# A change to a kernel

A Trainium2 kernel in raw Bass. Each change is traced through the code before it is run; then its result is given, and at the end why.

## The inputs

From the reference program:

~~~python
kernel_name = 'mk_xattn_seq_d4_seqx_r4_67b0c2'
~~~

The reference program's inputs, by name, type and shape:

~~~text
x: float32 [32, 128, 1024]
ctx_4096: float32 [32, 128, 1024]
mask_Bx1x4096_ff1: float32 [32, 1, 1024]
L0_xattn_W_in: float32 [384, 128]
L0_xattn_b_in: float32 [384]
L0_xattn_W_out: float32 [128, 128]
L0_xattn_b_out: float32 [128]
L1_xattn_W_in: float32 [384, 128]
L1_xattn_b_in: float32 [384]
L1_xattn_W_out: float32 [128, 128]
L1_xattn_b_out: float32 [128]
L2_xattn_W1: float32 [6, 6]
L2_xattn_g1: float32 [6]
L2_xattn_b1: float32 [6]
L2_xattn_W2: float32 [3, 6]
L2_xattn_g2: float32 [3]
L2_xattn_b2: float32 [3]
L2_xattn_W3: float32 [1, 3]
L2_xattn_g3: float32 [1]
L2_xattn_b3: float32 [1]
L3_xattn_W_in: float32 [384, 128]
L3_xattn_b_in: float32 [384]
L3_xattn_W_out: float32 [128, 128]
L3_xattn_b_out: float32 [128]
~~~

## The kernel

This version passes the check below. Parts that the changes do not touch are left out, as marked.

~~~python
from contextlib import ExitStack
import numpy as np
import concourse.bass as bass
from concourse import mybir
F32 = mybir.dt.float32
BF16 = mybir.dt.bfloat16
U16 = mybir.dt.uint16
ALU = mybir.AluOpType
ACT = mybir.ActivationFunctionType
AX = mybir.AxisListType
N, C, T = 32, 128, 1024
H, DH, CHUNK = 8, 16, 64
NT = T // 128
K, KP = 30, 32
ROUNDS = KP // 8
EPS = 1e-5
TINY = 1e-20
NEG_BIG = -3.0e38
LAYERS = 3
BPB = 4
BODY = N // BPB
BPD = 2
BODY_D = N // BPD
PAIRS = T // (2 * CHUNK)
# ... lines 25 to 27 left out
SPAN = STEPS // TILES
HALF = T // 2
# ... lines 30 to 33 left out
PARTS = [("q", 0), ("q", 1), ("k", 0), ("k", 1), ("v", 0), ("v", 1)]
# ... lines 35 to 38 left out
def projections_at(s):
    if s == 0:
        return [(what, 0, h) for what, h in PARTS]
    w, part = (s + len(PARTS)) // PAIRS, (s + len(PARTS)) % PAIRS
# ... lines 43 to 53 left out
USE = {u: n for n, u in enumerate(USES)}
NUSE = len(USES)
assert NUSE % 2 == 0
def flat(ap):
    return ap.rearrange("p a b -> p (a b)")
START = 1
# ... lines 60 to 62 left out
def attention_and_neighbours(nc, dram, keep):
    per_dv = [0]
    with ExitStack() as es:
        def sb(name, shape, dt=F32):
            return es.enter_context(nc.sbuf_tensor(name, shape, dt))
        def ps(name, shape, dt=F32):
            return es.enter_context(nc.psum_tensor(name, shape, dt))
        counts = []
        def sem(name):
            counts.append(es.enter_context(nc.semaphore(name)))
            return counts[-1]
        ident = sb("ident", [128, 128])
# ... lines 75 to 83 left out
        pow_half = sb("pow_half", [128, 1])
# ... lines 85 to 90 left out
        rest = sb("rest", [128, T])
# ... lines 92 to 105 left out
        stats = sb("stats", [128, 2, 6])
        moments = sb("moments", [128, 2, 2])
        rstd = sb("rstd", [128, 2, 3])
        dist = sb("dist", [128, 2, T])
        top8 = sb("top8", [128, ROUNDS, 8])
        nbr = sb("nbr", [128, BPB, NT, KP], U16)
# ... lines 112 to 116 left out
        consts_in = sem("consts_in")
# ... lines 118 to 134 left out
        normed = sem("normed")
# ... lines 136 to 141 left out
        moments_ready = sem("moments_ready")
        pool_ln = sem("pool_ln")
        rstd_ready = sem("rstd_ready")
# ... lines 145 to 151 left out
        passed = sem("passed")
        CONSTS = [(ident, dram["ident"]), (head_mask, dram["head_mask"]), (pick3, dram["pick3"]), (ones3, dram["ones3"]),
# ... lines 154 to 271 left out
        def _(act):
            act.wait_ge(consts_in, START + 16 * NCONST)
            act.wait_ge(zeroed, START + 2)
            with act.Fori(0, BODY) as i:
# ... lines 276 to 279 left out
                for s in ORDER:
# ... lines 281 to 294 left out
                    for name, pw, h in projections_at(s):
                        done = max(PAIRS * (pw - 1), 0)
                        if name != "v":
# ... lines 298 to 300 left out
                            dst, n = (q_t, 0) if name == "q" else (k_t, 1)
                            act.activation(dst[:, pw % 2, h * HALF:(h + 1) * HALF], bank, ACT.Identity, bias=b_in[:, pw % LAYERS, n:n + 1]).then_inc(free, 1)
                        else:
                            act.wait_ge(pv_ready, START + i * STEPS + done)
                            bank, free = produced((name, pw, h))
                            for e in range(2):
                                src = bank[64 * e:64 * e + 64, :].rearrange("p (m d) -> p m d", d=DH)
                                dst = v_b[64 * e:64 * e + 64, pw % 2, 8 * h:8 * h + 8, :].rearrange("p m (g e d) -> p (m g) e d", g=4, e=2)[:, :, e, :]
                                last = act.activation(dst, src, ACT.Identity)
                            last.then_inc(free, 1)
                    if s < STEPS and s % SPAN == 0:
# ... lines 312 to 314 left out
                        act.activation(dist[:, tt % 2, :], flat(PD[:, :, :]), ACT.Identity, scale=2.0,
                                       bias=xcol[:, u, tt % NT:tt % NT + 1]).then_inc(pd_copied, 1)
                    if s < STEPS:
# ... lines 318 to 320 left out
                        for g in range(8):
                            last = act.activation(prob[:, s % 4, g * CHUNK:(g + 1) * CHUNK], SC[:, s % 2, g * CHUNK:(g + 1) * CHUNK], ACT.Exp,
                                                  bias=row_max[:, s % 2, g:g + 1], accum_out=row_sum[:, s % 2, g:g + 1])
# ... lines 324 to 330 left out
                    if 0 <= r < STEPS:
                        act.wait_ge(pv_ready, START + i * STEPS + r + 1)
                        if r % 4 == 0:
                            before = USE[("y", (r // 4 - 2) // 2, r // 4 % 2)] + 1 if r // 4 >= 2 else 0
                            act.wait_ge(pj_ready, START + i * NUSE + before)
                        act.activation(o_t[:, (r // 4) % 2, (r % 4) * 128:(r % 4 + 1) * 128], OP[:, r % 2, :], ACT.Identity,
                                       bias=b_in[:, (r // PAIRS) % LAYERS, 2:3]).then_inc(o_ready, 1)
# ... lines 338 to 355 left out
        def _(pool):
# ... lines 357 to 360 left out
            with pool.Fori(0, BODY) as i:
                split = 0
                lnstep = 0
                for s in ORDER:
                    for ub in squares_at(s):
# ... lines 366 to 372 left out
                        def then(ins):
                            nonlocal split
                            split += 1
                            ins.then_inc(pool_split, 1)
                            pool.wait_ge(pool_split, START + i * SPLITS + split)
                            alone(pool)
# ... lines 379 to 403 left out
                    if 0 <= r < STEPS and r % 4 == 3 and (r // PAIRS) % LAYERS < 2:
# ... lines 405 to 410 left out
                        half = slice(h * HALF, (h + 1) * HALF)
# ... lines 412 to 427 left out
        def _(dve):
            dve.sem_inc(masked, BPB)
            dve.wait_ge(consts_in, START + 16 * NCONST)
            with dve.Fori(0, BODY) as i:
                def link(ins, plain=False):
                    per_dv[0] += 1
                    ins.then_inc(dve_step, 1)
                    dve.wait_ge(dve_step, START + i * DVE_STEPS + per_dv[0])
                    if plain:
                        alone(dve)
                for s in ORDER:
# ... lines 439 to 444 left out
                    if 0 <= r < STEPS:
                        dve.wait_ge(exped, START + i * STEPS + r + 1)
                        dve.wait_ge(normed, START + i * STEPS + max(r - 1, 0))
                        dve.reciprocal(row_rec[:, r % 2, :], row_sum[:, r % 2, :]).then_inc(recip_ready, 1)
                    r = s - LAG_Y
                    if 0 <= r < STEPS and r % 4 == 3:
# ... lines 451 to 458 left out
                        half = slice(h * HALF, (h + 1) * HALF)
                        dve.scalar_tensor_tensor(y_b[:, jj, half], PJ[:, n % 2, :], b_out[:, jj:jj + 1], mask[:, uu, half],
                                                 ALU.add, ALU.mult).then_inc(pj_free[n % 2], 1)
                        if jj == LAYERS - 1 and h == 1:
                            copied(dve, i, ("y", ww, 0))
                            copied(dve, i, ("y", ww, 1))
                            dve.sem_inc(masked, 1)
# ... lines 466 to 470 left out
                    if 0 <= r < STEPS and r % PAIRS == PAIRS - 1 and (r // PAIRS) % LAYERS < 2:
# ... lines 472 to 475 left out
                        dve.bn_aggr(moments[:, jj, :], stats[:, :, :]).then_inc(moments_ready, 1)
                    if 1 <= s <= STEPS:
                        tt, part = (s - 1) // SPAN, (s - 1) % SPAN
# ... lines 479 to 482 left out
                        for k in ((0, 1), (2,), (3,))[part]:
# ... lines 484 to 487 left out
                            else:
                                dve.max_index(nbr[:, uu, t, k * 8:(k + 1) * 8], top8[:, k, :], dist[:, tt % 2, :]).then_inc(topped, 1)
                        if part == SPAN - 1 and t == NT - 1:
                            dve.wait_ge(topped, START + i * TILES + tt + 1)
                            link(dve.tensor_copy(keep["nbr"][:, bass.ds(i * BPB + uu, 1), :],
                                            nbr[:, uu:uu + 1, :, :].rearrange("p u t k -> p u (t k)")))
# ... lines 494 to 498 left out
DEEP = 3
SPLIT_K = 21
NF = NT * K
def spherical_features(nc, dram, keep):
    with ExitStack() as es:
        def sb(name, shape, dt=F32):
            return es.enter_context(nc.sbuf_tensor(name, shape, dt))
        def ps(name, shape, dt=F32):
            return es.enter_context(nc.psum_tensor(name, shape, dt))
        counts = []
        def sem(name):
            counts.append(es.enter_context(nc.semaphore(name)))
            return counts[-1]
# ... lines 512 to 525 left out
        oh_a = sb("oh_a", [128, DEEP, 512], BF16)
# ... lines 527 to 541 left out
        at = sb("at", [128, 2, NF])
# ... lines 543 to 546 left out
        G = ps("G", [128, 2, 2, 512])
        consts_in = sem("b_consts_in")
# ... lines 549 to 556 left out
        oh_ready = sem("oh_ready")
# ... lines 558 to 564 left out
        at_ready = sem("at_ready")
        dstep = sem("b_dstep")
        passed = sem("b_passed")
# ... lines 568 to 570 left out
        def _(sp):
            sp.dma_start(ident_b[:, :], dram["ident_b"]).then_inc(consts_in, 16)
            sp.dma_start(pick_k[:, :, :], dram["pick_k"]).then_inc(consts_in, 16)
            sp.dma_start(iota8[:, :], dram["iota8"]).then_inc(consts_in, 16)
            sp.wait_ge(consts_in, START + 16 * NCONST)
        @block.gpsimd
        def _(pool):
            start_counts(pool, counts)
            with pool.Fori(0, N) as i:
                n = 0
                def then(ins):
                    nonlocal n
                    n += 1
                    ins.then_inc(table_step, 1)
                    pool.wait_ge(table_step, START + i * 4 + n)
                    pool.sem_inc(passed, 1)
                pool.wait_ge(own_ready, START + i + 1)
                pool.wait_ge(fetched, START + i * NT * QUADS)
                pool.sem_inc(passed, 1)
                src = own[:, :, :].rearrange("p t c -> p (t c)")
# ... lines 591 to 596 left out
        def _(pe):
            pe.wait_ge(consts_in, START + 16 * NCONST)
            with pe.Fori(0, N) as i:
# ... lines 600 to 606 left out
                for x in range(NT * QUADS + DEEP - 1):
                    if x < NT * QUADS:
                        t, q = x // QUADS, x % QUADS
                        pe.wait_ge(oh_ready, START + i * NT * QUADS + max(x - DEEP + 1, 0))
# ... lines 611 to 615 left out
                    if x >= 0:
# ... lines 617 to 619 left out
                        pe.wait_ge(oh_ready, START + i * NT * QUADS + x + 1)
                        for k in range(q * KQ, min(q * KQ + KQ, K)):
                            half, at_k = (0, k) if k < SPLIT_K else (1, k - SPLIT_K)
# ... lines 623 to 627 left out
        def _(act):
            def features(f, stage):
# ... lines 630 to 638 left out
                if stage == 2:
                    act.wait_ge(ratio_ready, START + f + 1)
                    act.activation(at[:, :, :], ratio[:, :, :], ACT.Arctan).then_inc(at_ready, 1)
            def one_hots(i, f):
# ... lines 643 to 645 left out
                act.activation(rows[0:32, :], LT[:, :], ACT.Identity).then_inc(lt_copied, 1)
                for x in range(NT * QUADS):
# ... lines 648 to 650 left out
                    act.activation(oh_a[:, x % DEEP, 0:cols], BC[:, x % DEEP, 0:cols], ACT.Relu, scale=-1.0, bias=1.0).then_inc(oh_ready, 1)
# ... lines 652 to 659 left out
        def _(dve):
            dve.memset(rows[96:98, :], 1.0)
            dve.wait_ge(consts_in, START + 16 * NCONST)
            n, base = 0, 0
            def link(ins):
                nonlocal n
                n += 1
                ins.then_inc(dstep, 1)
                dve.wait_ge(dstep, START + base + n)
            def features(f, stage):
# ... lines 670 to 676 left out
                if stage == 1:
# ... lines 678 to 681 left out
                    dve.tensor_tensor(xx[:, :, :], xx[:, :, :], degen[:, :, :], ALU.add).then_inc(yx_ready, 1)
# ... lines 683 to 690 left out
                if stage == 3:
                    dve.wait_ge(at_ready, START + f + 1)
# ... lines 693 to 700 left out
                    link(dve.tensor_tensor(keep["sph"][:, 1:3, bass.ds(f, 1), :], at[:, :, :].unsqueeze(2), turn[:, :, :].unsqueeze(2), ALU.mult))
            def gather(i, f):
# ... lines 703 to 710 left out
                dve.tensor_copy(own[:, :, :].rearrange("p t c -> p (t c)"), keep["pts"][:, bass.ds(i, 1), :].rearrange("p u k -> p (u k)")).then_inc(own_ready, 1)
# ... lines 712 to 717 left out
                dve.sem_inc(rows_ready, 1)
                if f is not None:
                    features(f, 0)
                for t in range(NT):
                    dve.wait_ge(fetched, START + (i * NT + t + 1) * QUADS)
                    for half, k0, k1 in ((0, 0, SPLIT_K), (1, SPLIT_K, K)):
                        src = G[:, t % 2, half, 0:(k1 - k0) * 24].rearrange("p (k b c) -> p k b c", b=8, c=3)
                        dst = cand[:, t % 2, k0 * 24:k1 * 24].rearrange("p (k b c) -> p k b c", b=8, c=3)
# ... lines 726 to 749 left out
M_ALL = float(N * T * K)
COLS = N * NF
PIECES = 8
# ... lines 753 to 758 left out
def batch_norms(nc, dram, keep):
    S = keep["sph"][:, :, :, :].rearrange("p c n k -> p c (n k)")
    att = keep["sph"][:, :, :, :].rearrange("p c n k -> p (c n k)")[:, COLS:COLS + N * NT * KP].rearrange("p (m k) -> p m k", k=KP)
    with ExitStack() as es:
        def sb(name, shape, dt=F32):
            return es.enter_context(nc.sbuf_tensor(name, shape, dt))
        def ps(name, shape, dt=F32):
            return es.enter_context(nc.psum_tensor(name, shape, dt))
        def sem(name):
            return es.enter_context(nc.semaphore(name))
# ... lines 769 to 774 left out
        minus_half = sb("minus_half", [128, 6])
        part = sb("part", [128, 6, PIECES])
# ... lines 777 to 794 left out
        top = sb("top", [128, N * NT])
# ... lines 796 to 808 left out
        def wait(eng, name):
            eng.wait_ge(serial, SERIAL.index(name) + 1)
        def mark(ins):
            ins.then_inc(serial, 1)
# ... lines 813 to 817 left out
        def _(sp):
            for dst, name in small:
                sp.dma_start(dst, dram[name].broadcast_to([128, dst.shape[1]])).then_inc(par_in, 16)
            sp.wait_ge(par_in, 16 * len(small))
        @block.tensor
        def _(pe):
            for before, name, cols in (("sum1", "all1", 3), ("sum_sq1", "all_sq1", 6), ("sum2", "all2", 3), ("sum_sq2", "all_sq2", 3),
                                       ("sum3", "all3", 1), ("sum_sq3", "all_sq3", 1)):
                wait(pe, before)
                mark(pe.matmul(SUM[:, 0:cols], ones[:, :], partial[:, 0:cols], start=True, stop=True))
        @block.gpsimd
        def _(pool):
            pool.memset(minus_half[:, :], -0.5).then_inc(plink, 1)
            pool.wait_ge(plink, 1)
            n = 1
            for name in ("1", "2", "3"):
                wait(pool, "var" + name)
                pool.tensor_scalar(var_eps[:, :], var[:, :], 1.0, EPS, ALU.mult, ALU.add).then_inc(plink, 1)
# ... lines 836 to 839 left out
        def _(act):
# ... lines 841 to 857 left out
            for y in range(6 * PIECES):
                x, j = y // 6, y % 6
                act.wait_ge(lrelued, max(y - 1, 0))
                act.activation(u[:, y % 2, :], S[:, 0, piece(x)], ACT.Identity, scale=u1[:, j, 0:1], bias=shifts[0][:, j:j + 1]).then_inc(lin, 1)
# ... lines 862 to 864 left out
            for y in range(3 * PIECES):
                x, o = y // 3, y % 3
                act.wait_ge(lrelued, 6 * PIECES + max(y - 1, 0))
                act.activation(u[:, y % 2, :], S[:, o, piece(x)], ACT.Identity, scale=gain[:, o:o + 1], bias=shift[:, o:o + 1]).then_inc(act_g, 1)
# ... lines 869 to 875 left out
        def _(dve):
            n = 0
            def link(ins):
                nonlocal n
                n += 1
                ins.then_inc(dlink, 1)
                dve.wait_ge(dlink, n)
# ... lines 883 to 902 left out
            scale = 1.0 / M_ALL
# ... lines 904 to 917 left out
            for y in range(6 * PIECES + 1):
                x, j = y // 6, y % 6
                if y < 6 * PIECES:
                    dve.wait_ge(lin, y + 1)
                    link(dve.scalar_tensor_tensor(u[:, y % 2, :], S[:, 1, piece(x)], u1[:, j, 1:2], u[:, y % 2, :], ALU.mult, ALU.add))
                    link(dve.scalar_tensor_tensor(u[:, y % 2, :], S[:, 2, piece(x)], u1[:, j, 2:3], u[:, y % 2, :], ALU.mult, ALU.add))
# ... lines 924 to 926 left out
                if y >= 0:
# ... lines 928 to 930 left out
                    for o in range(3):
                        dst = S[:, o, piece(x)] if j == 5 else p2[:, o, :]
                        if j == 0:
                            last = dve.tensor_scalar(dst, h[:, y % 2, :], w2[:, o, j:j + 1], None, ALU.mult)
                        else:
                            last = dve.scalar_tensor_tensor(dst, h[:, y % 2, :], w2[:, o, j:j + 1], p2[:, o, :], ALU.mult, ALU.add)
                    last.then_inc(used_h, 1)
            dve.wait_ge(used_h, 6 * PIECES)
            def norm(name, width):
                mark(dve.tensor_reduce(partial[:, 0:width], S[:, 0:width, :], AX.X, ALU.add))
# ... lines 941 to 943 left out
                mark(dve.tensor_reduce(partial[:, 0:width], part[:, 0:width, :], AX.X, ALU.add))
                wait(dve, "all_sq" + name)
                mark(dve.tensor_scalar(var[:, 0:width], SUM[:, 0:width], 1.0 / M_ALL, None, ALU.mult))
                wait(dve, "pow" + name)
# ... lines 948 to 950 left out
                mark(dve.tensor_tensor(shift[:, 0:width], shift[:, 0:width], b[:, 0:width], ALU.add))
            norm("2", 3)
            for y in range(3 * PIECES):
                x, o = y // 3, y % 3
                dve.wait_ge(act_g, y + 1)
                dve.scalar_tensor_tensor(h[:, y % 2, :], u[:, y % 2, :], SLOPE, u[:, y % 2, :], ALU.mult, ALU.max).then_inc(lrelued, 1)
                dve.wait_ge(lrelued, 6 * PIECES + y + 1)
                if y:
                    dve.wait_ge(used_g, y)
                if o == 0:
                    last = dve.tensor_scalar(S[:, 0, piece(x)], h[:, y % 2, :], w3[:, o:o + 1], None, ALU.mult)
                else:
                    last = dve.scalar_tensor_tensor(S[:, 0, piece(x)], h[:, y % 2, :], w3[:, o:o + 1], S[:, 0, piece(x)], ALU.mult, ALU.add)
                last.then_inc(used_g, 1)
            dve.wait_ge(used_g, 3 * PIECES)
            norm("3", 1)
            dve.memset(att[:, :, K:KP], 0.0)
            wait(dve, "logit")
            link(dve.scalar_tensor_tensor(S[:, 0, :], S[:, 0, :], SLOPE, S[:, 0, :], ALU.mult, ALU.max))
            logit = S[:, 0, :].rearrange("p (m k) -> p m k", k=K)
            wide = [128, N * NT, K]
            link(dve.tensor_reduce(top[:, :], logit, AX.X, ALU.max))
            mark(dve.tensor_tensor(logit, logit, top[:, :].unsqueeze(2).to_broadcast(wide), ALU.subtract))
            wait(dve, "exp")
            link(dve.tensor_reduce(total[:, :], logit, AX.X, ALU.add))
            link(dve.reciprocal(total[:, :], total[:, :]))
# ... lines 977 to 983 stand in the diff
            return es.enter_context(nc.sbuf_tensor(name, shape, dt))
        def ps(name, shape, dt=F32):
            return es.enter_context(nc.psum_tensor(name, shape, dt))
        counts = []
        def sem(name):
# ... lines 989 to 1020 stand in the diff
        x2_in = [sem(f"x2_in{u}") for u in range(BPD)]
        y3_in = [sem(f"y3_in{u}") for u in range(BPD)]
        copied_in = sem("copied_in")
        split = sem("d_split")
# ... lines 1025 to 1213 stand in the diff
                "pts": es.enter_context(nc.sbuf_tensor("pts_all", [128, N, 3 * NT], F32))}
        attention_and_neighbours(nc, dram, keep)
        keep["sph"] = es.enter_context(nc.sbuf_tensor("sph_all", [128, 3, N, NF], F32))
        spherical_features(nc, dram, keep)
        batch_norms(nc, dram, keep)
        neighbour_sum(nc, dram, keep)
def high_bits(a):
    return (np.asarray(a, np.float32).view(np.uint32) >> 16).astype(np.uint16)
def widened(bits):
    return (np.asarray(bits).astype(np.uint32) << 16).view(np.float32)
def constants():
    out = {"ident": np.eye(128, dtype=np.float32)}
    hm = np.zeros((C, 4, 2), np.float32)
    for c in range(C):
        h = c // DH
        hm[c, 2 * (h // 4) + h % 2, (h // 2) % 2] = DH ** -0.5
    out["head_mask"] = hm.reshape(C, 8)
    pick = np.zeros((96, 128), np.float32)
    pick[[0, 32, 64]] = 1.0
    out["pick3"] = high_bits(pick)
    out["ones3"] = high_bits(np.ones((3, 128)))
    left, parts = np.float32(-1e9), []
    for _ in range(3):
        parts.append(widened(high_bits(left)))
        left = left - parts[-1]
    assert left == 0
    out["neg3"] = np.array(parts, np.float32).reshape(3, 1)
    out["half_neg"] = np.full((128, 128), -0.5, np.float32)
    out["pow_half"] = np.full((128, 1), -0.5, np.float32)
    out["perm3"] = np.eye(128, dtype=np.float32)[:, [0, 2, 1]]
    out["ident_b"] = high_bits(np.eye(128))
    a = np.arange(128)
    pk = np.zeros((98, K, 128), np.float32)
    high_sq = widened(high_bits(a * a))
    for k in range(K):
        pk[k, k] = -2.0 * a
        pk[32 + k, k] = 1.0
        pk[64 + k, k] = 1.0
        pk[96, k] = high_sq
# ... lines 1253 to 1260 stand in the diff
def kernel(**inputs):
    import concourse.bacc as _bacc
    from concourse.bass_utils import run_bass_kernel_spmd as _run
    nc = _bacc.Bacc("TRN2", target_bir_lowering=False, num_devices=1)
    arrays, dram = {}, {}
    def given(name, a):
        a = np.ascontiguousarray(a)
        arrays[f"in_{name}"] = a
        return nc.dram_tensor(f"in_{name}", a.shape, mybir.dt.from_np(a.dtype), kind="ExternalInput").ap()
    dram["x"] = given("x", inputs["x"])
    dram["ctx"] = given("ctx", inputs["ctx_4096"])
    dram["mask"] = given("mask", inputs["mask_Bx1x4096_ff1"])
    dram["w_in"] = [given(f"{l}_w_in", np.asarray(inputs[f"{l}_W_in"]).T) for l in _LAYER_NAMES]
    dram["w_out"] = [given(f"{l}_w_out", np.asarray(inputs[f"{l}_W_out"]).T) for l in _LAYER_NAMES]
    dram["b_in"] = [given(f"{l}_b_in", np.asarray(inputs[f"{l}_b_in"]).reshape(3, C).T) for l in _LAYER_NAMES]
    dram["b_out"] = [given(f"{l}_b_out", np.asarray(inputs[f"{l}_b_out"]).reshape(C, 1)) for l in _LAYER_NAMES]
    for name in ("W1", "W2", "W3", "g1", "g2", "g3", "b1", "b2", "b3"):
        dram[name] = given(name, np.asarray(inputs[f"L2_xattn_{name}"]).reshape(1, -1))
    for name, a in constants().items():
        dram[name] = given(name, a)
        if a.dtype == np.uint16:
            dram[name] = dram[name].bitcast(BF16)
    dram["x2"] = nc.dram_tensor("x2_scratch", (N, C, T), F32, kind="Internal").ap()
    dram["y3"] = nc.dram_tensor("y3_scratch", (N, C, T), F32, kind="Internal").ap()
    dram["out"] = nc.dram_tensor("out", (N, C, T), F32, kind="ExternalOutput").ap()
    build(nc, dram)
    r = _run(nc, [arrays], core_ids=[0])
    return r.results[0]["out"]
~~~

## The check

Each version is built for the chip and then run in the instruction-level simulator with its race detector on. The run must end, and the outputs must be finite and agree with the reference within bounds. A version can fail by a data race, a semaphore race, a deadlock, NaN or inf, wrong values, a read of memory that it has not written, or a refusal by the build. The simulator fills memory that was never written with NaN and refuses most reads of bytes that still belong to an earlier tile.

## Change 1, to the kernel above

~~~diff
--- before.py
+++ after.py
@@ -977,7 +977,7 @@
             link(dve.tensor_tensor(att[:, :, 0:K], logit, total[:, :].unsqueeze(2).to_broadcast(wide), ALU.mult))
     keep["att"] = att
 GROUPS = 32
-LAG_E = 1
+DM_BANKS = 4
 def neighbour_sum(nc, dram, keep):
     with ExitStack() as es:
         def sb(name, shape, dt=F32):
@@ -989,32 +989,32 @@
             counts.append(es.enter_context(nc.semaphore(name)))
             return counts[-1]
         ident = sb("d_ident", [128, 128])
-        iota_a = sb("iota_a", [128, 128, GROUPS], BF16)
-        iota_j = sb("iota_j", [128, 32, GROUPS], BF16)
+        iota = sb("iota_a", [128, 128], BF16)
         eight_q = sb("eight_q", [128, 1])
         minus_half = sb("d_minus_half", [128, 1])
         nb = sb("nb", [128, NT * KP], U16)
         nb_t = sb("nb_t", [128, NT * KP], U16)
         lo_u = sb("lo_u", [128, NT * KP], U16)
         hi_u = sb("hi_u", [128, NT * KP], U16)
-        lo = sb("lo", [128, NT, GROUPS], BF16)
-        hj = sb("hj", [128, NT, GROUPS], BF16)
+        lo2 = sb("lo2", [128, BPD, NT, GROUPS, 2], BF16)
+        hj2 = sb("hj2", [128, BPD, NT, GROUPS, 2], BF16)
         at_n = sb("at_n", [128, NT * KP])
         at_t = sb("at_t", [128, NT * KP])
         rest = sb("d_rest", [128, 2, NT * KP])
-        at3 = sb("at3", [128, 3, NT, GROUPS], BF16)
-        oh_a = sb("d_oh_a", [128, 2, 128, GROUPS], BF16)
-        oh_j = sb("oh_j", [128, 2, 32, GROUPS], BF16)
-        placed = sb("placed", [128, 2, 3, 32, GROUPS], BF16)
+        at3 = sb("at3", [128, BPD, 3, NT, GROUPS, 2], BF16)
+        oh_a = sb("d_oh_a", [128, 2, GROUPS, 128], BF16)
+        oh_j = sb("oh_j", [128, 2, GROUPS, 32], BF16)
+        placed = sb("placed", [128, 2, 3, GROUPS, 32], BF16)
         x2 = sb("d_x2", [128, BPD, T])
         y3 = sb("d_y3", [128, BPD, T])
-        x2_t = sb("x2_t", [128, NT, 128])
-        dense = sb("dense", [128, 8, HALF])
+        x2_t = sb("x2_t", [128, BPD, NT, 128])
+        spare = keep["sph"][:, :, :, :].rearrange("p c n k -> p (c n k)")
+        dense = [spare[:, at:at + 8 * HALF].rearrange("p (m n) -> p m n", m=8) for at in (0, COLS + N * NT * KP)]
         y = sb("d_y", [128, BPD, T])
         stats = sb("d_stats", [128, 2, 6])
         moments = sb("d_moments", [128, 2])
         rstd = sb("d_rstd", [128, 3])
-        DM = ps("DM", [128, 2, 512])
+        DM = ps("DM", [128, DM_BANKS, 512])
         XT = ps("XT", [128, 2, 512])
         AG = ps("AG", [128, 2, 512])
         consts_in = sem("d_consts_in")
@@ -1025,189 +1025,252 @@
         at_ready = sem("d_at_ready")
         at3_ready = sem("at3_ready")
         oh_ready = sem("d_oh_ready")
+        oh_j_ready = sem("oh_j_ready")
         placed_ready = sem("placed_ready")
-        low_placed = sem("low_placed")
-        oh_j_ready = sem("oh_j_ready")
         dense_ready = sem("dense_ready")
         dense_copied = sem("dense_copied")
         xt_ready = sem("xt_ready")
         xt_copied = sem("xt_copied")
         summed = sem("summed")
         read_out = sem("read_out")
-        y3_added = sem("y3_added")
+        xy_ready = sem("xy_ready")
         moments_ready = sem("d_moments_ready")
         pool_ln = sem("d_pool_ln")
         rstd_ready = sem("d_rstd_ready")
         normed = sem("d_normed")
         out_done = [sem(f"out_done{u}") for u in range(BPD)]
         dstep = sem("d_dstep")
+        dve_stats = sem("dve_stats")
         passed = sem("d_passed")
-        CONSTS = [(ident[:, :], "ident"), (iota_a[:, :, :], "iota_a"), (iota_j[:, :, :], "iota_j"), (eight_q[:, :], "eight_q"),
-                  (minus_half[:, :], "pow_half")]
+        CONSTS = [(ident[:, :], "ident"), (iota[:, :], "iota_a"), (eight_q[:, :], "eight_q"), (minus_half[:, :], "pow_half")]
         block = es.enter_context(nc.Block())
+        def all_batches(eng, body):
+            for u in range(BPD):
+                body(0, u)
+            with eng.Fori(1, BODY_D - 1) as i:
+                for u in range(BPD):
+                    body(i, u)
+            for u in range(BPD):
+                body(BODY_D - 1, u)
+        def counter(i, u):
+            return lambda n, k=0: (i * BPD + u) * n + k
+        def is_first(i, u):
+            return isinstance(i, int) and i == 0 and u == 0
+        def is_last(i, u):
+            return isinstance(i, int) and i == BODY_D - 1 and u == BPD - 1
         @block.sync
         def _(sp):
             for dst, name in CONSTS:
                 sp.dma_start(dst, dram[name]).then_inc(consts_in, 16)
-            with sp.Fori(0, BODY_D) as i:
-                for u in range(BPD):
-                    sp.wait_ge(out_done[u], START + i * 16)
-                    sp.dma_start(x2[:, u, :], dram["x2"][i * BPD + u]).then_inc(x2_in[u], 16)
-                    sp.dma_start(y3[:, u, :], dram["y3"][i * BPD + u]).then_inc(y3_in[u], 16)
+            for u in range(BPD):
+                sp.wait_ge(out_done[u], START)
+                sp.dma_start(x2[:, u, :], dram["x2"][u]).then_inc(x2_in[u], 16)
+                sp.dma_start(y3[:, u, :], dram["y3"][u]).then_inc(y3_in[u], 16)
+            def body(i, u):
+                b = counter(i, u)
+                more = not (isinstance(i, int) and i == BODY_D - 1)
+                if more:
+                    sp.wait_ge(xt_ready, START + b(1, 1))
+                    sp.wait_ge(xy_ready, START + b(1, 1))
+                    sp.dma_start(x2[:, u, :], dram["x2"][b(1, BPD)]).then_inc(x2_in[u], 16)
+                    sp.wait_ge(read_out, START + b(2, 2))
+                    sp.dma_start(y3[:, u, :], dram["y3"][b(1, BPD)]).then_inc(y3_in[u], 16)
+                sp.wait_ge(normed, START + b(1, 1))
+                sp.dma_start(dram["out"][b(1)], y[:, u, :]).then_inc(out_done[u], 16)
+            all_batches(sp, body)
+            for u in range(BPD):
+                sp.wait_ge(out_done[u], START + BODY_D * 16)
         @block.tensor
         def _(pe):
             pe.wait_ge(consts_in, START + 16 * len(CONSTS))
-            with pe.Fori(0, BODY_D) as i:
-                for u in range(BPD):
-                    def b(n, k=0):
-                        return (i * BPD + u) * n + k
-                    pe.wait_ge(x2_in[u], START + (i + 1) * 16)
-                    pe.wait_ge(xt_copied, START + b(1))
-                    for t in range(NT):
-                        last = pe.transpose(XT[:, t // 4, (t % 4) * 128:(t % 4 + 1) * 128], x2[:, u, t * 128:(t + 1) * 128], ident[:, :])
-                    last.then_inc(xt_ready, 1)
-                    for hh in range(2):
-                        for t in range(4 * hh, 4 * hh + 4):
-                            pe.wait_ge(oh_ready, START + b(NT, t + 1))
-                            pe.wait_ge(placed_ready, START + b(NT, t + 1))
-                            pe.wait_ge(low_placed, START + b(NT, t + 1))
-                            for e in range(2):
-                                pe.wait_ge(dense_copied, START + (b(2 * NT, 2 * t + e - 1) if (t or e or u) else i * BPD * 2 * NT))
-                                for g in range(16 * e, 16 * e + 16):
-                                    for part in range(3):
-                                        last = pe.matmul(DM[:, e, (g % 16) * 32:(g % 16 + 1) * 32], oh_a[:, t % 2, :, g],
-                                                         placed[:, t % 2, part, :, g], start=(part == 0), stop=(part == 2))
-                                last.then_inc(dense_ready, 1)
-                        if hh == 0:
-                            pe.wait_ge(xt_copied, START + b(1, 1))
-                        pe.wait_ge(dense_copied, START + b(2 * NT, 8 * hh + 8))
-                        pe.wait_ge(read_out, START + (b(2, hh - 1) if (hh or u) else i * BPD * 2))
-                        for m in range(8):
-                            last = pe.matmul(AG[:, hh, :], x2_t[:, m, :], dense[:, m, :], start=(m == 0), stop=(m == 7))
-                        last.then_inc(summed, 1)
+            def weighted_sum(b, u, hh, part):
+                if part == 0:
+                    pe.wait_ge(xt_copied, START + b(1, 1))
+                    pe.wait_ge(dense_copied, START + b(2 * NT, 8 * hh + 8))
+                    pe.wait_ge(read_out, START + b(2))
+                for m in range(4 * part, 4 * part + 4):
+                    last = pe.matmul(AG[:, hh, :], x2_t[:, u, m, :], dense[hh][:, m, :], start=(m == 0), stop=(m == 7))
+                if part == 1:
+                    last.then_inc(summed, 1)
+            def body(i, u):
+                b = counter(i, u)
+                pe.wait_ge(x2_in[u], START + (i + 1) * 16)
+                pe.wait_ge(xt_copied, START + b(1))
+                for t in range(NT):
+                    last = pe.transpose(XT[:, t // 4, (t % 4) * 128:(t % 4 + 1) * 128], x2[:, u, t * 128:(t + 1) * 128], ident[:, :])
+                last.then_inc(xt_ready, 1)
+                for t in range(NT):
+                    pe.wait_ge(oh_ready, START + b(NT, t + 1))
+                    pe.wait_ge(placed_ready, START + b(NT, t + 1))
+                    for e in range(2):
+                        x = 2 * t + e
+                        if x >= DM_BANKS or not is_first(i, u):
+                            pe.wait_ge(dense_copied, START + b(2 * NT, x - DM_BANKS + 1))
+                        for g in range(16 * e, 16 * e + 16):
+                            for part in range(3):
+                                last = pe.matmul(DM[:, x % DM_BANKS, (g % 16) * 32:(g % 16 + 1) * 32], oh_a[:, t % 2, g, :],
+                                                 placed[:, t % 2, part, g, :], start=(part == 0), stop=(part == 2))
+                        last.then_inc(dense_ready, 1)
+                    if t < 2 and not is_first(i, u):
+                        before = counter(i, u - 1)
+                        weighted_sum(before, (u - 1) % BPD, 1, t)
+                    if t in (4, 5):
+                        weighted_sum(b, u, 0, t - 4)
+            all_batches(pe, body)
+            last_batch = counter(BODY_D - 1, BPD - 1)
+            for part in range(2):
+                weighted_sum(last_batch, BPD - 1, 1, part)
         @block.scalar
         def _(act):
-            with act.Fori(0, BODY_D) as i:
-                for u in range(BPD):
-                    def b(n, k=0):
-                        return (i * BPD + u) * n + k
-                    act.wait_ge(at_ready, START + b(1))
-                    act.activation(at_n[:, :].rearrange("p (n k) -> p n k", k=KP), keep["att"][:, bass.ds((i * BPD + u) * NT, NT), :],
-                                   ACT.Identity).then_inc(copied_in, 1)
-                    act.wait_ge(xt_ready, START + b(1, 1))
-                    act.wait_ge(summed, START + b(2))
-                    act.activation(x2_t[:, :, :].rearrange("p t c -> p (t c)"), flat(XT[:, :, :]), ACT.Identity).then_inc(xt_copied, 1)
-                    for x in range(2 * NT):
-                        t, e = x // 2, x % 2
-                        act.wait_ge(dense_ready, START + b(2 * NT, x + 1))
-                        if x in (0, NT):
-                            act.wait_ge(summed, START + b(2, x // NT))
-                        src = DM[:, e, :].rearrange("p (g q m) -> p g q m", q=4, m=8)
-                        at0 = (t % 4) * 128 + e * 64
-                        dst = dense[:, :, at0:at0 + 64].rearrange("p m (g q) -> p g q m", q=4)
-                        act.activation(dst, src, ACT.Identity).then_inc(dense_copied, 1)
-                    act.wait_ge(rstd_ready, START + b(1, 1))
-                    act.activation(y[:, u, :], y[:, u, :], ACT.Identity, scale=rstd[:, 1:2], bias=rstd[:, 2:3]).then_inc(normed, 1)
-                    act.wait_ge(normed, START + b(1, 1))
-                    act.dma_start(dram["out"][i * BPD + u], y[:, u, :]).then_inc(out_done[u], 16)
-            for u in range(BPD):
-                act.wait_ge(out_done[u], START + BODY_D * 16)
+            def weights(b):
+                act.wait_ge(at_ready, START + b(1))
+                act.activation(at_n[:, :].rearrange("p (n k) -> p n k", k=KP), keep["att"][:, bass.ds(b(NT), NT), :],
+                               ACT.Identity).then_inc(copied_in, 1)
+            def normalise(b, u):
+                act.wait_ge(rstd_ready, START + b(1, 1))
+                act.activation(y[:, u, :], y[:, u, :], ACT.Identity, scale=rstd[:, 1:2], bias=rstd[:, 2:3]).then_inc(normed, 1)
+            def body(i, u):
+                b = counter(i, u)
+                act.wait_ge(xt_ready, START + b(1, 1))
+                if not is_first(i, u):
+                    act.wait_ge(summed, START + b(2, -1))
+                act.activation(x2_t[:, u, :, :].rearrange("p t c -> p (t c)"), flat(XT[:, :, :]), ACT.Identity).then_inc(xt_copied, 1)
+                for x in range(2 * NT):
+                    t, e = x // 2, x % 2
+                    act.wait_ge(dense_ready, START + b(2 * NT, x + 1))
+                    if x == NT and not is_first(i, u):
+                        act.wait_ge(summed, START + b(2))
+                    src = DM[:, x % DM_BANKS, :].rearrange("p (g q m) -> p m q g", q=4, m=8)
+                    dst = dense[t // 4][:, :, (t % 4) * 128:(t % 4 + 1) * 128].rearrange("p m (q e g) -> p e m q g", q=4, e=2)[:, e]
+                    act.activation(dst, src, ACT.Identity).then_inc(dense_copied, 1)
+                    if x == 3 and not is_last(i, u):
+                        weights(counter(i, u + 1))
+                    if x == 7 and not is_first(i, u):
+                        normalise(counter(i, u - 1), (u - 1) % BPD)
+            weights(counter(0, 0))
+            all_batches(act, body)
+            normalise(counter(BODY_D - 1, BPD - 1), BPD - 1)
         @block.gpsimd
         def _(pool):
             start_counts(pool, counts)
-            with pool.Fori(0, BODY_D) as i:
+            def split_weights(b, u, read_before):
                 n = 0
-                def then(ins, plain=True):
+                def then(ins):
                     nonlocal n
                     n += 1
                     ins.then_inc(split, 1)
-                    pool.wait_ge(split, START + i * 6 * BPD + n)
+                    pool.wait_ge(split, START + b(4, n))
                     pool.sem_inc(passed, 1)
-                for u in range(BPD):
-                    def b(n, k=0):
-                        return (i * BPD + u) * n + k
-                    flat3 = at3[:, :, :, :].rearrange("p s t g -> p s (t g)")
-                    pool.wait_ge(at_ready, START + b(1, 1))
-                    pool.wait_ge(placed_ready, START + b(NT))
-                    pool.sem_inc(passed, 1)
-                    then(pool.tensor_copy(flat3[:, 0, :], at_t[:, :]))
-                    then(pool.tensor_tensor(rest[:, 0, :], at_t[:, :], flat3[:, 0, :], ALU.subtract))
-                    then(pool.tensor_copy(flat3[:, 1, :], rest[:, 0, :]))
-                    then(pool.tensor_tensor(rest[:, 1, :], rest[:, 0, :], flat3[:, 1, :], ALU.subtract))
-                    pool.tensor_copy(flat3[:, 2, :], rest[:, 1, :]).then_inc(at3_ready, 1)
-                    pool.wait_ge(at3_ready, START + b(1, 1))
-                    pool.wait_ge(y3_in[u], START + (i + 1) * 16)
-                    for t in range(NT):
-                        pool.wait_ge(oh_j_ready, START + b(NT, t + 1))
-                        pool.wait_ge(dense_ready, START + (b(2 * NT, 2 * (t - 1)) if (t or u) else i * BPD * 2 * NT))
-                        pool.tensor_tensor(placed[:, t % 2, 2, :, :], oh_j[:, t % 2, :, :],
-                                           at3[:, 2, t:t + 1, :].to_broadcast([128, 32, GROUPS]), ALU.mult).then_inc(low_placed, 1)
-                        if t in (4 + LAG_E, NT - 1):
-                            hh = 0 if t < NT - 1 else 1
-                            pool.wait_ge(read_out, START + b(2, hh + 1))
-                            half = slice(hh * HALF, (hh + 1) * HALF)
-                            pool.tensor_tensor(y[:, u, half], y[:, u, half], y3[:, u, half], ALU.add).then_inc(y3_added, 1)
-                    pool.wait_ge(moments_ready, START + b(1, 1))
-                    pool.wait_ge(normed, START + b(1))
-                    pool.sem_inc(passed, 1)
-                    then(pool.tensor_scalar(rstd[:, 0:1], moments[:, 1:2], 1.0, EPS, ALU.mult, ALU.add))
-                    then(pool.tensor_tensor(rstd[:, 1:2], rstd[:, 0:1], minus_half[:, :], ALU.pow))
-                    pool.tensor_scalar(rstd[:, 2:3], moments[:, 0:1], rstd[:, 1:2], -1.0, ALU.mult, ALU.mult).then_inc(rstd_ready, 1)
+                parts = at3[:, u, :, :, :, :].rearrange("p s t g two -> p s (t g) two")
+                wide = [128, NT * KP, 2]
+                pool.wait_ge(at_ready, START + b(1, 1))
+                if read_before:
+                    pool.wait_ge(placed_ready, START + b(NT, -NT))
+                pool.sem_inc(passed, 1)
+                then(pool.tensor_copy(parts[:, 0], at_t[:, :].unsqueeze(2).to_broadcast(wide)))
+                then(pool.tensor_tensor(rest[:, 0, :], at_t[:, :], parts[:, 0, :, 0], ALU.subtract))
+                then(pool.tensor_copy(parts[:, 1], rest[:, 0, :].unsqueeze(2).to_broadcast(wide)))
+                then(pool.tensor_tensor(rest[:, 1, :], rest[:, 0, :], parts[:, 1, :, 0], ALU.subtract))
+                pool.tensor_copy(parts[:, 2], rest[:, 1, :].unsqueeze(2).to_broadcast(wide)).then_inc(at3_ready, 1)
+                pool.wait_ge(at3_ready, START + b(1, 1))
+            def inverse_deviation(b):
+                pool.wait_ge(moments_ready, START + b(1, 1))
+                pool.wait_ge(normed, START + b(1))
+                pool.sem_inc(passed, 1)
+                pool.tensor_scalar(rstd[:, 0:1], moments[:, 1:2], 1.0, EPS, ALU.mult, ALU.add).then_inc(pool_ln, 1)
+                pool.wait_ge(pool_ln, START + b(2, 1))
+                pool.sem_inc(passed, 1)
+                pool.tensor_tensor(rstd[:, 1:2], rstd[:, 0:1], minus_half[:, :], ALU.pow).then_inc(pool_ln, 1)
+                pool.wait_ge(pool_ln, START + b(2, 2))
+                pool.sem_inc(passed, 1)
+                pool.tensor_scalar(rstd[:, 2:3], moments[:, 0:1], rstd[:, 1:2], -1.0, ALU.mult, ALU.mult).then_inc(rstd_ready, 1)
+            def body(i, u):
+                b = counter(i, u)
+                pool.wait_ge(x2_in[u], START + (i + 1) * 16)
+                pool.wait_ge(y3_in[u], START + (i + 1) * 16)
+                pool.sem_inc(passed, 1)
+                pool.tensor_tensor(y3[:, u, :], y3[:, u, :], x2[:, u, :], ALU.add).then_inc(xy_ready, 1)
+                if not is_first(i, u):
+                    inverse_deviation(counter(i, u - 1))
+                if not is_last(i, u):
+                    split_weights(counter(i, u + 1), (u + 1) % BPD, not is_first(i, u))
+            pool.wait_ge(consts_in, START + 16 * len(CONSTS))
+            split_weights(counter(0, 0), 0, False)
+            all_batches(pool, body)
+            inverse_deviation(counter(BODY_D - 1, BPD - 1))
         @block.vector
         def _(dve):
             dve.wait_ge(consts_in, START + 16 * len(CONSTS))
-            with dve.Fori(0, BODY_D) as i:
+            def indices(b, u):
                 n = 0
-                def link(ins, plain=False):
+                def link(ins):
                     nonlocal n
                     n += 1
                     ins.then_inc(dstep, 1)
-                    dve.wait_ge(dstep, START + i * D_STEPS + n)
-                    if plain:
-                        dve.sem_inc(passed, 1)
-                for u in range(BPD):
-                    def b(n, k=0):
-                        return (i * BPD + u) * n + k
-                    link(dve.tensor_copy(nb[:, :], keep["nbr"][:, bass.ds(i * BPD + u, 1), :].rearrange("p u k -> p (u k)")))
-                    link(dve.transpose(nb_t[:, :], nb[:, :]))
-                    link(dve.tensor_scalar(lo_u[:, :], nb_t[:, :], 127, None, ALU.bitwise_and))
-                    link(dve.tensor_scalar(hi_u[:, :], nb_t[:, :], 7, None, ALU.logical_shift_right))
-                    dve.tensor_copy(lo[:, :, :].rearrange("p t g -> p (t g)"), lo_u[:, :])
-                    link(dve.tensor_scalar(hj[:, :, :].rearrange("p t g -> p (t g)"), hi_u[:, :], eight_q[:, 0:1], None, ALU.add))
-                    dve.wait_ge(copied_in, START + b(1, 1))
-                    dve.wait_ge(at3_ready, START + b(1))
-                    dve.transpose(at_t[:, :], at_n[:, :]).then_inc(at_ready, 1)
-                    for t in range(NT + 1):
-                        if t < NT:
-                            dve.wait_ge(dense_ready, START + (b(2 * NT, 2 * (t - 1)) if (t or u) else i * BPD * 2 * NT))
-                            wide = [128, 128, GROUPS]
-                            dve.tensor_tensor(oh_a[:, t % 2, :, :], lo[:, t:t + 1, :].to_broadcast(wide), iota_a[:, :, :], ALU.is_equal).then_inc(oh_ready, 1)
-                            wide = [128, 32, GROUPS]
-                            dve.tensor_tensor(oh_j[:, t % 2, :, :], hj[:, t:t + 1, :].to_broadcast(wide), iota_j[:, :, :], ALU.is_equal).then_inc(oh_j_ready, 1)
-                            dve.wait_ge(oh_j_ready, START + b(NT, t + 1))
-                            if t == 0:
-                                dve.wait_ge(at3_ready, START + b(1, 1))
-                            for part in range(2):
-                                last = dve.tensor_tensor(placed[:, t % 2, part, :, :], oh_j[:, t % 2, :, :],
-                                                         at3[:, part, t:t + 1, :].to_broadcast(wide), ALU.mult)
-                            last.then_inc(placed_ready, 1)
-                        if t in (4 + LAG_E, NT):
-                            hh = 0 if t < NT else 1
-                            dve.wait_ge(summed, START + b(2, hh + 1))
-                            if hh == 0:
-                                dve.wait_ge(out_done[u], START + i * 16)
-                            half = slice(hh * HALF, (hh + 1) * HALF)
-                            view = "p (t q g) -> p t g q"
-                            dve.tensor_tensor(y[:, u, half].rearrange(view, q=4, g=GROUPS), AG[:, hh, :].rearrange("p (t g q) -> p t g q", q=4, g=GROUPS),
-                                              x2[:, u, half].rearrange(view, q=4, g=GROUPS), ALU.add).then_inc(read_out, 1)
-                    dve.wait_ge(y3_added, START + b(2, 2))
-                    dve.bn_stats(stats[:, 0, :], y[:, u, 0:HALF])
-                    link(dve.bn_stats(stats[:, 1, :], y[:, u, HALF:T]))
-                    dve.wait_ge(rstd_ready, START + b(1))
-                    dve.sem_inc(passed, 1)
-                    dve.bn_aggr(moments[:, :], stats[:, :, :]).then_inc(moments_ready, 1)
-                assert n == D_STEPS, n
-D_STEPS = BPD * (5 + 1)
+                    dve.wait_ge(dstep, START + b(D_STEPS, n))
+                link(dve.tensor_copy(nb[:, :], keep["nbr"][:, bass.ds(b(1), 1), :].rearrange("p u k -> p (u k)")))
+                link(dve.transpose(nb_t[:, :], nb[:, :]))
+                dve.tensor_scalar(lo_u[:, :], nb_t[:, :], 127, None, ALU.bitwise_and)
+                link(dve.tensor_scalar(hi_u[:, :], nb_t[:, :], 7, None, ALU.logical_shift_right))
+                wide = [128, NT * KP, 2]
+                dve.tensor_copy(lo2[:, u, :, :, :].rearrange("p t g two -> p (t g) two"), lo_u[:, :].unsqueeze(2).to_broadcast(wide))
+                link(dve.tensor_scalar(hj2[:, u, :, :, :].rearrange("p t g two -> p (t g) two"), hi_u[:, :].unsqueeze(2).to_broadcast(wide),
+                                       eight_q[:, 0:1], None, ALU.add))
+                assert n == D_STEPS
+            def weights(b):
+                dve.wait_ge(copied_in, START + b(1, 1))
+                dve.wait_ge(at3_ready, START + b(1))
+                dve.transpose(at_t[:, :], at_n[:, :]).then_inc(at_ready, 1)
+            def spread(b, i, u, t):
+                if t >= 2 or not is_first(i, u):
+                    dve.wait_ge(dense_ready, START + b(2 * NT, 2 * (t - 1)))
+                wide = [128, GROUPS, 64, 2]
+                dve.tensor_tensor(oh_a[:, t % 2, :, :].rearrange("p g (a two) -> p g a two", two=2),
+                                  lo2[:, u, t, :, :].unsqueeze(2).to_broadcast(wide),
+                                  iota[:, :].rearrange("p (a two) -> p a two", two=2).unsqueeze(1).to_broadcast(wide), ALU.is_equal).then_inc(oh_ready, 1)
+                wide = [128, GROUPS, 16, 2]
+                one_hot = oh_j[:, t % 2, :, :].rearrange("p g (j two) -> p g j two", two=2)
+                dve.tensor_tensor(one_hot, hj2[:, u, t, :, :].unsqueeze(2).to_broadcast(wide),
+                                  iota[:, 0:32].rearrange("p (j two) -> p j two", two=2).unsqueeze(1).to_broadcast(wide), ALU.is_equal).then_inc(oh_j_ready, 1)
+                dve.wait_ge(oh_j_ready, START + b(NT, t + 1))
+                if t == 0:
+                    dve.wait_ge(at3_ready, START + b(1, 1))
+                for part in range(3):
+                    last = dve.tensor_tensor(placed[:, t % 2, part, :, :].rearrange("p g (j two) -> p g j two", two=2), one_hot,
+                                             at3[:, u, part, t, :, :].unsqueeze(2).to_broadcast(wide), ALU.mult)
+                last.then_inc(placed_ready, 1)
+            def read_sum(b, u, hh):
+                dve.wait_ge(summed, START + b(2, hh + 1))
+                half = slice(hh * HALF, (hh + 1) * HALF)
+                dve.tensor_tensor(y[:, u, half], AG[:, hh, :], y3[:, u, half], ALU.add).then_inc(read_out, 1)
+            def moments_of(b, u):
+                read_sum(b, u, 1)
+                dve.wait_ge(read_out, START + b(2, 2))
+                dve.bn_stats(stats[:, 0, :], y[:, u, 0:HALF])
+                dve.bn_stats(stats[:, 1, :], y[:, u, HALF:T]).then_inc(dve_stats, 1)
+                dve.wait_ge(dve_stats, START + b(1, 1))
+                dve.wait_ge(rstd_ready, START + b(1))
+                dve.sem_inc(passed, 1)
+                dve.bn_aggr(moments[:, :], stats[:, :, :]).then_inc(moments_ready, 1)
+            def body(i, u):
+                b = counter(i, u)
+                for t in range(NT):
+                    spread(b, i, u, t)
+                    if t == 2 and not is_first(i, u):
+                        moments_of(counter(i, u - 1), (u - 1) % BPD)
+                    if t == 3 and not is_last(i, u):
+                        indices(counter(i, u + 1), (u + 1) % BPD)
+                    if t == 4 and not is_last(i, u):
+                        weights(counter(i, u + 1))
+                    if t == 6:
+                        dve.wait_ge(xy_ready, START + b(1, 1))
+                        dve.wait_ge(out_done[u], START + i * 16)
+                        read_sum(b, u, 0)
+            indices(counter(0, 0), 0)
+            weights(counter(0, 0))
+            all_batches(dve, body)
+            moments_of(counter(BODY_D - 1, BPD - 1), BPD - 1)
+D_STEPS = 4
 def build(nc, dram):
     with ExitStack() as es:
         keep = {"nbr": es.enter_context(nc.sbuf_tensor("nbr_all", [128, N, NT * KP], U16)),
@@ -1253,8 +1316,7 @@
         pk[97, k] = a * a - high_sq
     out["pick_k"] = high_bits(pk)
     out["iota8"] = np.tile(np.arange(8, dtype=np.float32), (128, 1))
-    out["iota_a"] = high_bits(np.tile(np.arange(128, dtype=np.float32)[None, :, None], (128, 1, 32)))
-    out["iota_j"] = high_bits(np.tile(np.arange(32, dtype=np.float32)[None, :, None], (128, 1, 32)))
+    out["iota_a"] = high_bits(np.tile(np.arange(128, dtype=np.float32)[None, :], (128, 1)))
     out["eight_q"] = (8 * (np.arange(128, dtype=np.float32) // 32)).reshape(128, 1)
     return out
 _LAYER_NAMES = ["L0_xattn", "L1_xattn", "L3_xattn"]
~~~

### Trace

1. Hunks in order.
- `LAG_E` goes and `DM_BANKS = 4` arrives.
- Buffers: one `iota` [128,128] replaces two; `lo2`, `hj2`, `at3` gain a BPD dimension and a trailing pair; `oh_a`, `oh_j`, `placed` become group-major; `x2_t` is doubled; `dense` becomes two views of `keep["sph"]`; `DM` has 4 banks.
- Semaphores: `low_placed` and `y3_added` are removed; `xy_ready` and `dve_stats` are added.
- Loops: `all_batches` peels i=0 and i=15 around `Fori(1, 15)`.
- SP prefetches two batches ahead and now stores `out`. PE delays the second weighted sum into the next batch. Act fetches weights ahead and normalises late. Pool adds x2 into y3. DVE builds all three `placed` parts.
- Constants: `iota_a` is (128,128) and `iota_j` is removed.

2. Space. `sph` has 3·32·240 = 23040 floats per partition, with COLS = 7680. `att` holds 7680..15872. The dense views hold 0..4096 and 15872..19968, both inside the tensor and off `att`. The new SBUF buffers shrink overall: `iota_a`/`iota_j` (10 KiB) and `dense` (16 KiB) leave. PSUM is DM 4 + XT 2 + AG 2 = 8 banks, exactly the count the Trainium skill's PSUM page gives per partition. It fits.

3. Loop indices. BODY_D = 16, so batches 0,1, then 2..29, then 30,31. `counter(i, u - 1)` at u=0 gives 2i-1; `counter(i, u + 1)` at u=1 gives 2i+2, at most 30 inside the loop. The prefetch `dram["x2"][b(1, BPD)]` at i=14, u=1 reaches 31. i=15 skips it. All are in bounds.

4. SP and input buffers. x2 for b+2 overwrites x2[u] after `xt_ready` ≥ START+b+1 (PE transposes) and `xy_ready` ≥ START+b+1 (Pool add); these are its only readers. y3 is reloaded after `read_out` ≥ START+2b+2, so both AG adds have read it. Can one `x2_in[u]` wait be met by two DMAs? The next DMA is issued only after PE and Pool passed their waits for the current one, so no. `out_done[u]` takes one store at a time, since y[u] is rewritten only after `dve.wait_ge(out_done[u], START + i * 16)`.

5. DM banks. Batch 0 writes x=0..3 without a wait into four fresh banks. x=4 waits `dense_copied` ≥ START+1, hence x=0 copied. In batch b, x=0 waits 16b-3, which covers x=12 of b-1 in bank 0; x=15 waits 16b+12, covering x=11. PE and Act never meet in one bank.

6. Dense slots. Act writes dense[0] after `summed` ≥ START+2b-1. Summed order is hh0 of 0 →1, hh1 of 0 →2, hh0 of 1 →3; so 2b-1 is hh0 of b-1, the last reader of dense[0]. At x=8 the wait 2b is hh1 of b-1, the last reader of dense[1]. `x2_t[:, u]` was last read by batch b-2, sum 2b-2, covered. PE waits `dense_copied` 16b+8 or 16b+16 before reading. Closed.

7. Does the split AG accumulation lose its bits? `weighted_sum` issues m=0..3, then DM matmuls with start=True, then m=4..7. The PSUM page says first_mm clears only the bank of its output; DM and AG banks differ. AG[hh] is restarted after `read_out` ≥ START+2b, which covers both halves of b-1. DVE can read AG[1] only after `summed` counts it. Sound.

8. One-hot slots. `spread` at t=2 of batch 0 waits `dense_ready` START+2, so t=0's matmuls are complete. For b≥1, t=0 waits 16b-2 (t=6 of b-1, slot 0) and t=1 waits 16b. `placed_ready` rides on part 2; parts 0 and 1 precede it on the VectorE queue, which the PSUM page calls strict FIFO. `oh_j` is read back only after `oh_j_ready` b·8+t+1. `at3` has `at3_ready` b+1 waited at t=0.

9. Weights pipeline. Act writes at_n after `at_ready` ≥ START+b; DVE transposes after `copied_in` b+1 and `at3_ready` START+b, so Pool has finished with at_t. Pool overwrites at3[u] after `placed_ready` 8b-8, meaning all of b-2, the previous user of the slot; b=1 needs none. Its `split` uses four `then` calls against b(4,n). `indices` has four `link` calls, equal to D_STEPS. The lo2 copy has no link of its own, but the following linked hj2 write is waited on.

10. Deadlock, middle batch b.
- PE t=0 needs oh/placed t=0, whose at3 was split by Pool in body b-1.
- PE then sums hh1 of b-1 over t=0,1, needing `dense_copied` 16b, which Act reaches in batch b-1.
- DVE after spread(2) waits `summed` 2b, which PE gives at t=1 using only spread(0..1).
- Pool gets `moments_ready`, gives `rstd_ready`; Act waits for it only after the x=7 copy, so PE can still meet 16b+8 at t=4.
- DVE at t=4 waits `copied_in` b+2, given by Act at x=3; Pool then splits b+1.
- DVE at t=6 waits `summed` 2b+1, from PE t=5, which needs spread(5).

SP body b-2 waits `read_out` 2b-2 and `normed` b-1, both given in batch b-1. No cycle appears.

11. Ends. Batch 0 skips the delayed work. After batch 31 PE adds hh1 (`read_out` 62 was given at t=2), DVE runs `moments_of`, Pool `inverse_deviation`, Act `normalise`, SP stores. Every final wait has its producer.

12. Statistics. `read_sum` has one PSUM input and y3. bn_stats waits `read_out` 2b+2; bn_aggr waits `dve_stats` b+1 and `rstd_ready` START+b, so moments is free. Pool waits `normed` START+b before rewriting rstd. Pool also waits `consts_in` before reading `minus_half`.

13. Values and shapes. src `p m q g` is [128,8,4,16]; dst after `[:, e]` is the same, column q·32+e·16+g. The old column (e·16+g)·4+q was permuted by the old DVE view to q·32+e·16+g, so the result agrees. oh_a compares lo2 [128,32,1→64,2] with iota [128,1→32,64,2], indexed [g,a]; PE takes `[g, :]`. Values up to 127 are exact in bf16. Three free dimensions were already used by the old AG add on DVE. `parts[:, 0, :, 0]` has 256 elements against at_t's 256. y = AG + (y3 + x2) is only a different order of addition.

14. Hidden lines: `start_counts` and the block boundary are left out; the new semaphores all enter `counts` through `sem`. The riskiest new access is Act's write of dense[1] while PE still owes hh1 of the previous batch; `act.wait_ge(summed, START + b(2))` at x == NT closes it. No fault was found, so the forecast is a pass, with some doubt left for builder rules that are not visible.

Verdict before the run: it passes the check (chance of passing: 84 in 100).

### Result

The version passed the check. It also gave the right result on a Trainium2 chip.

## Why change 1 passed

A near version was refused by the build:

~~~text
AssertionError: ran out of SBUF while allocating tensor dense (dt.float32[128, 2, 8, 512]); need 32768B, have 26656B (base=202688, top=229344)
  line 1347, in kernel: build(nc, dram)
  line 1281, in build: neighbour_sum(nc, dram, keep)
  line 1011, in neighbour_sum: dense = sb("dense", [128, 2, 8, HALF])
  line 984, in sb: return es.enter_context(nc.sbuf_tensor(name, shape, dt))
~~~

From that version to this one:

~~~diff
--- before.py
+++ after.py
@@ -1009,5 +1009,6 @@
         y3 = sb("d_y3", [128, BPD, T])
         x2_t = sb("x2_t", [128, BPD, NT, 128])
-        dense = sb("dense", [128, 2, 8, HALF])
+        spare = keep["sph"][:, :, :, :].rearrange("p c n k -> p (c n k)")
+        dense = [spare[:, at:at + 8 * HALF].rearrange("p (m n) -> p m n", m=8) for at in (0, COLS + N * NT * KP)]
         y = sb("d_y", [128, BPD, T])
         stats = sb("d_stats", [128, 2, 6])
@@ -1089,5 +1090,5 @@
                     pe.wait_ge(read_out, START + b(2))
                 for m in range(4 * part, 4 * part + 4):
-                    last = pe.matmul(AG[:, hh, :], x2_t[:, u, m, :], dense[:, hh, m, :], start=(m == 0), stop=(m == 7))
+                    last = pe.matmul(AG[:, hh, :], x2_t[:, u, m, :], dense[hh][:, m, :], start=(m == 0), stop=(m == 7))
                 if part == 1:
                     last.then_inc(summed, 1)
@@ -1141,5 +1142,5 @@
                         act.wait_ge(summed, START + b(2))
                     src = DM[:, x % DM_BANKS, :].rearrange("p (g q m) -> p m q g", q=4, m=8)
-                    dst = dense[:, t // 4, :, (t % 4) * 128:(t % 4 + 1) * 128].rearrange("p m (q e g) -> p e m q g", q=4, e=2)[:, e]
+                    dst = dense[t // 4][:, :, (t % 4) * 128:(t % 4 + 1) * 128].rearrange("p m (q e g) -> p e m q g", q=4, e=2)[:, e]
                     act.activation(dst, src, ACT.Identity).then_inc(dense_copied, 1)
                     if x == 3 and not is_last(i, u):
~~~

The easiest place to break is SBUF space, because `dense` doubles to one buffer per half. The near version kept `dense = sb("dense", [128, 2, 8, HALF])`: 2·8·512·4 = 32768 B per partition, and the message gives 26656 B left (229344 − 202688). The builder refuses a tensor larger than what remains; that rule comes from the message.

This version allocates nothing for `dense`. It takes two views of `keep["sph"]`, at floats 0 to 4096 and 15872 to 19968 of 23040. `att` occupies 7680 to 15872, so the weights that Act still reads are untouched. The printed code of `neighbour_sum` uses no other part of `keep["sph"]`, so the overwritten features are dead there. `y`, at 8192 B, then fits in the 26656 B.

Reuse of the views over time is held by Act's waits. Before x = 0 it waits `summed` at 2b−1, the hh 0 sum of the previous batch; at x == NT it waits `act.wait_ge(summed, START + b(2))`, the hh 1 sum. PE reads a half only after `dense_copied` reaches 16b+8 or 16b+16. Dropping either wait is not run.

The trace in hindsight. The forecast was right. Step 2 decided it: the views end at 4096 and at 19968 of 23040 and miss `att`. Its "shrink overall" recounts correctly: 26624 B leave and 12032 B arrive, a net fall of 14592 B per partition. It did not say that the overwritten part of `sph` is dead, which the printed `neighbour_sum` shows. Step 6 closed the reuse of the two halves. Step 14 left `start_counts`, the block boundary and unseen builder rules open; the pass settles those for this version in the simulator, and the separate chip run gave the right result.

To carry over. When a buffer is doubled by placing it in another tensor's space, check its bytes against the room left, that its range misses the data still read there, and that each half is rewritten only after its last reader.
